# Prologue operand splitting regrouped by weight matrix, with the second input group's split moved to another engine and per-group semaphores

A Trainium2 kernel in raw Bass, reviewed for correctness before it was run.

## The reference

~~~python
import numpy as np
import jax
import jax.numpy as jnp
def _softmax(x, axis=-1):
    return jax.nn.softmax(x, axis=axis)
def _gelu(x):
    return jax.nn.gelu(x, approximate=True)
def _silu(x):
    return jax.nn.silu(x)
def _sigmoid(x):
    return jax.nn.sigmoid(x)
def _layernorm(x, axis=-1, eps=1e-05):
    m = jnp.mean(x, axis=axis, keepdims=True)
    v = jnp.var(x, axis=axis, keepdims=True)
    return (x - m) / jnp.sqrt(v + eps)
def _scatter_add(tgt, idx, src, axis=0):
    return tgt.at[idx].add(src)
def _segment_sum(src, seg, n):
    return jax.ops.segment_sum(src, seg, n)
kernel_name = 'mk_cond_resid_d1_seqx_r4_f2d16c'
def setup_inputs(seed: int=0):
    np.random.seed(seed)
    _w = jnp.asarray
    def _rec_inputs():
        import jax
        import jax.numpy as jnp
        _rk = jax.random.key(seed)
        x = -0.000125 + 0.9999 * jax.random.normal(jax.random.fold_in(_rk, 1), (8, 512, 256), jnp.float32)
        _lenS = 512 - jax.random.randint(jax.random.fold_in(_rk, 7), (8,), 0, max(1, 512 // 4) + 1, jnp.int32)
        _lenS2 = 512 - jax.random.randint(jax.random.fold_in(_rk, 8), (8,), 0, max(1, 512 // 4) + 1, jnp.int32)
        cond_1024 = -0.00493535 + 1.00056 * jax.random.normal(jax.random.fold_in(_rk, 11), (8, 256), jnp.float32)
        return (x, cond_1024)
    x, cond_1024 = _rec_inputs()
    def _L0_cond_setup():
        import jax, jax.numpy as jnp
        import numpy as np
        INPUT_DIM = 256
        LATENT_DIM = 256
        key = jax.random.key(seed)
        ks = jax.random.split(key, 8)
        B, T = (64, 128)
        concat_dim = INPUT_DIM + LATENT_DIM
        s = lambda fan_in: 1.0 / np.sqrt(fan_in)
        return {'x': jax.random.normal(ks[0], (B, T, INPUT_DIM), dtype=jnp.float32), 'h0': jax.random.normal(ks[1], (B, LATENT_DIM), dtype=jnp.float32), 'w_W': jax.random.uniform(ks[2], (concat_dim, 2 * LATENT_DIM), jnp.float32, -s(concat_dim), s(concat_dim)), 'w_b': jax.random.uniform(ks[3], (2 * LATENT_DIM,), jnp.float32, -s(concat_dim), s(concat_dim)), 'wx_W': jax.random.uniform(ks[4], (INPUT_DIM, LATENT_DIM), jnp.float32, -s(INPUT_DIM), s(INPUT_DIM)), 'wx_b': jax.random.uniform(ks[5], (LATENT_DIM,), jnp.float32, -s(INPUT_DIM), s(INPUT_DIM)), 'wh_W': jax.random.uniform(ks[6], (LATENT_DIM, LATENT_DIM), jnp.float32, -s(LATENT_DIM), s(LATENT_DIM)), 'wh_b': jax.random.uniform(ks[7], (LATENT_DIM,), jnp.float32, -s(LATENT_DIM), s(LATENT_DIM))}
    _L0_cond_all = _L0_cond_setup()
    _L0_cond_in = {k: v for k, v in _L0_cond_all.items() if k in ('w_W', 'w_b', 'wx_W', 'wx_b', 'wh_W', 'wh_b')}
    del _L0_cond_all
    return {'x': x, 'cond_1024': cond_1024, 'L0_cond_w_W': _L0_cond_in['w_W'], 'L0_cond_w_b': _L0_cond_in['w_b'], 'L0_cond_wx_W': _L0_cond_in['wx_W'], 'L0_cond_wx_b': _L0_cond_in['wx_b'], 'L0_cond_wh_W': _L0_cond_in['wh_W'], 'L0_cond_wh_b': _L0_cond_in['wh_b']}
def reference(x, cond_1024, L0_cond_w_W, L0_cond_w_b, L0_cond_wx_W, L0_cond_wx_b, L0_cond_wh_W, L0_cond_wh_b):
    import jax
    import jax.numpy as jnp
    def _L0_cond_ref(x, h0, w_W, w_b, wx_W, wx_b, wh_W, wh_b):
        import jax, jax.numpy as jnp
        import numpy as np
        INPUT_DIM = 256
        LATENT_DIM = 256
        xT = jnp.swapaxes(x, 0, 1)
        def step(h, x_t):
            fused = jax.nn.sigmoid(jnp.concatenate([x_t, h], axis=-1) @ w_W + w_b)
            hidden_state, output_state = jnp.split(fused, 2, axis=-1)
            memory_state = x_t @ wx_W + wx_b + hidden_state * (h @ wh_W + wh_b)
            h_new = output_state * h + (1.0 - output_state) * jnp.tanh(memory_state)
            return (h_new, h_new)
        _, hs = jax.lax.scan(step, h0, xT)
        return jnp.swapaxes(hs, 0, 1)
    x = x + _L0_cond_ref(x, cond_1024, L0_cond_w_W, L0_cond_w_b, L0_cond_wx_W, L0_cond_wx_b, L0_cond_wh_W, L0_cond_wh_b)
    return x
_drawn_inputs = setup_inputs
def setup_inputs(seed=0):
    import zlib
    import numpy as np
    out = dict(_drawn_inputs(seed))
    spreads = {}
    factors = {'L0_cond_w_b': 8.0, 'L0_cond_wh_b': 3.805}
    for name, (base, spread) in spreads.items():
        noise = np.random.default_rng([zlib.crc32(name.encode()), seed]).standard_normal(out[name].shape)
        drawn = base * np.exp(spread * noise) if base else spread * noise
        out[name] = jnp.asarray(drawn.astype(out[name].dtype))
    for name, factor in factors.items():
        out[name] = (out[name] * factor).astype(out[name].dtype)
    return out
~~~

## The kernel before

This version passed the check below.

~~~python
import concourse.bass as bass
from concourse import mybir
from contextlib import ExitStack
def gated_recurrence(nc, x, h0, w_state, w_input, bias, out):
    fp32 = mybir.dt.float32
    bf16 = mybir.dt.bfloat16
    ALU = mybir.AluOpType
    ACT = mybir.ActivationFunctionType
    AX = mybir.AxisListType
    P = 128
    B = h0.shape[2]
    KC = h0.shape[1]
    G = KC * B
    T = x.shape[1] // G
    PARTS = 3
    GATES = w_state.shape[2] // (KC * P)
    R, Z, C = range(GATES)
    BIASES = GATES + 1
    HIDDEN, CANDIDATE = 2, 3
    SLOTS = PARTS + 1
    GROUP = 8
    BLOCK = 2 * GROUP
    NB = T // BLOCK
    ctx = ExitStack()
    with ctx:
        def sb(name, shape, dt):
            return ctx.enter_context(nc.sbuf_tensor(name, shape, dt))
        def pb(name):
            return ctx.enter_context(nc.psum_tensor(name, [P, 512], fp32))
        def sem(name):
            return ctx.enter_context(nc.semaphore(name))
        X = sb("X", [P, NB + 1, BLOCK * G], fp32)
        xsplit = sb("xsplit", [P, 2, PARTS, GROUP * G], fp32)
        wi32 = sb("wi32", [P, KC, GATES * KC * P], fp32)
        ws32 = sb("ws32", [P, KC, GATES * KC * P], fp32)
        wi = sb("wi", [P, PARTS, KC, GATES * KC * P], bf16)
        ws = sb("ws", [P, PARTS, KC, GATES * KC * P], bf16)
        bias32 = sb("bias32", [P, P], fp32)
        bparts = sb("bparts", [P, PARTS, P], bf16)
        brows = sb("brows", [P, P], bf16)
        pick = sb("pick", [P, BIASES * KC, GROUP * B], bf16)
        hist = sb("hist", [P, 2, PARTS, 2 * G], fp32)
        h0_sb = sb("h0_sb", [P, G], fp32)
        reset_row = sb("reset_row", [P, SLOTS * G], fp32)
        mix_row = sb("mix_row", [P, 2 * G], fp32)
        update = sb("update", [P, G], fp32)
        warm = sb("warm", [P, 1], fp32)
        bank_r = [pb(f"bank_r{i}") for i in range(2)]
        bank_z = [pb(f"bank_z{i}") for i in range(2)]
        bank_c = [pb(f"bank_c{i}") for i in range(2)]
        chain = pb("bank_chain")[:, 0:(3 + SLOTS) * G]
        reset_sum = chain[:, 0:G]
        candidate_row = chain[:, G:3 * G]
        memory = chain[:, 3 * G:]
        bank_zs = pb("bank_zs")
        update_sum = bank_zs[:, 0:G]
        weights_in = [sem(f"weights_in{k}") for k in range(2 * KC)]
        bias_in, h0_in, x_first_in = sem("bias_in"), sem("h0_in"), sem("x_first_in")
        x_in = sem("x_in")
        warm_zeroed = sem("warm_zeroed")
        zeroed = sem("zeroed")
        rows_filled = sem("rows_filled")
        consts_ready = sem("consts_ready")
        bias_steps = sem("bias_steps")
        first_ready, rest_ready = sem("first_ready"), sem("rest_ready")
        second_ready, third_ready = sem("second_ready"), sem("third_ready")
        input_copied = sem("input_copied")
        input_mid = sem("input_mid")
        input_split = sem("input_split")
        state_ready = sem("state_ready")
        mid_ready = sem("mid_ready")
        low_ready = sem("low_ready")
        reset_summed = sem("reset_summed")
        update_summed = sem("update_summed")
        reset_reduced = sem("reset_reduced")
        update_reduced = sem("update_reduced")
        update_ready = sem("update_ready")
        memory_ready = sem("memory_ready")
        y_ready = sem("y_ready")
        memory_operands = sem("memory_operands")
        state_operands = sem("state_operands")
        y_out = sem("y_out")
        CONSTS = 2 * PARTS
        block = ctx.enter_context(nc.Block())
        def state(q, part=0):
            return hist[:, q, part, 1::2]
        def state_upper(q, part):
            return hist[:, q, part, :].bitcast(bf16)[:, 3::4]
        def upper(words):
            return words.bitcast(bf16)[:, 1::2]
        def part_sums(bank, s4):
            return bank[:, s4 * PARTS * G:(s4 + 1) * PARTS * G].rearrange("p (k c) -> p k c", k=PARTS)
        def memory_sums(par, s4):
            return bank_c[par][:, s4 * SLOTS * G:(s4 + 1) * SLOTS * G]
        pieces = [(w32[:, kc, :], [w[:, i, kc, :] for i in range(PARTS)], dram[:, kc, :])
                  for w32, w, dram in ((wi32, wi, w_input), (ws32, ws, w_state)) for kc in range(KC)]
        @block.sync
        def _(sp):
            def load(to, n, loaded):
                sp.dma_start(X[:, bass.ds(to, 1), :].rearrange("p a c -> p (a c)"),
                             x[:, bass.ds(n * (BLOCK * G), BLOCK * G)]).then_inc(loaded, 16)
            def store(n):
                sp.wait_ge(y_ready, n * BLOCK + BLOCK)
                sp.dma_start(out[:, bass.ds(n * (BLOCK * G), BLOCK * G)],
                             X[:, bass.ds(n, 1), :].rearrange("p a c -> p (a c)")).then_inc(y_out, 16)
            for k, (words, parts, dram) in enumerate(pieces):
                sp.dma_start(words, dram).then_inc(weights_in[k], 16)
                if k == 0:
                    load(0, 0, x_first_in)
            load(1, 1, x_in)
            with sp.Fori(0, NB - 2) as n:
                sp.wait_ge(x_in, n * 16 + 16)
                load(n + 2, n + 2, x_in)
                store(n)
            sp.wait_ge(x_in, (NB - 1) * 16)
            load(NB, NB - 1, x_in)
            store(NB - 2)
            store(NB - 1)
            sp.wait_ge(y_out, 16 * NB)
            sp.wait_ge(x_in, 16 * NB)
        @block.gpsimd
        def _(pool):
            nc.gpsimd.memset(warm[:, :], 0.0).then_inc(warm_zeroed, 1)
            nc.gpsimd.memset(brows[:, :], 0.0).then_inc(zeroed, 1)
            nc.gpsimd.memset(pick[:, :, :], 0.0).then_inc(zeroed, 1)
            pool.wait_ge(zeroed, 2)
            for i in range(PARTS):
                if i >= 1:
                    pool.wait_ge(consts_ready, i)
                v = pick[32 * i:32 * i + 32, :, :]
                nc.gpsimd.affine_select(out=v, in_=v, compare_op=ALU.not_equal, fill=1.0, base=0,
                                        pattern=[[-1, BIASES * KC], [0, GROUP * B]], channel_multiplier=1
                                        ).then_inc(consts_ready, 1)
            pool.wait_ge(consts_ready, PARTS)
            pool.wait_ge(bias_in, 16)
            nc.gpsimd.tensor_copy(bparts[:, 0, :], bias32[:, :]).then_inc(bias_steps, 1)
            pool.wait_ge(bias_steps, 1)
            nc.gpsimd.tensor_tensor(bias32[:, :], bias32[:, :], bparts[:, 0, :], ALU.subtract).then_inc(bias_steps, 1)
            pool.wait_ge(bias_steps, 2)
            nc.gpsimd.tensor_copy(bparts[:, 1, :], bias32[:, :]).then_inc(bias_steps, 1)
            pool.wait_ge(bias_steps, 3)
            nc.gpsimd.tensor_tensor(bparts[:, 2, :], bias32[:, :], bparts[:, 1, :], ALU.subtract).then_inc(bias_steps, 1)
            pool.wait_ge(bias_steps, 4)
            for i in range(PARTS):
                if i >= 1:
                    pool.wait_ge(consts_ready, PARTS + i)
                rows = slice(32 * i, 32 * i + 32)
                nc.gpsimd.tensor_copy(brows[rows, :], bparts[rows, i, :]).then_inc(consts_ready, 1)
            pool.wait_ge(consts_ready, CONSTS)
            with pool.Fori(0, NB) as n:
                for s in range(BLOCK):
                    pool.wait_ge(low_ready, n * BLOCK + (s + 2))
                    y = X[:, bass.ds(n, 1), s * G:(s + 1) * G].rearrange("p a c -> p (a c)")
                    nc.gpsimd.tensor_tensor(y, y, state(1 - s % 2), ALU.add).then_inc(y_ready, 1)
        @block.scalar
        def _(act):
            act.dma_start(h0_sb[:, :], h0.rearrange("p k b -> p (k b)")).then_inc(h0_in, 16)
            act.dma_start(bias32[:, :], bias).then_inc(bias_in, 16)
            act.wait_ge(warm_zeroed, 1)
            nc.scalar.activation(warm[:, :], warm[:, :], ACT.Sigmoid)
            for k in range(len(pieces) + 1):
                if k < len(pieces):
                    words, parts, _ = pieces[k]
                    act.wait_ge(weights_in[k], 16)
                    nc.scalar.activation(parts[0], words, ACT.Copy).then_inc(first_ready, 1)
                if k == 0:
                    act.wait_ge(x_first_in, 16)
                    for g in range(2):
                        nc.scalar.activation(xsplit[:, g, 0, :], X[:, 0, g * GROUP * G:(g + 1) * GROUP * G],
                                             ACT.Copy).then_inc(input_copied, 1)
                if k >= 1:
                    words, parts, _ = pieces[k - 1]
                    act.wait_ge(rest_ready, k)
                    nc.scalar.activation(parts[1], words, ACT.Copy).then_inc(second_ready, 1)
            act.wait_ge(rows_filled, 3)
            with act.Fori(0, NB) as n:
                for s in range(BLOCK):
                    q, par, s4 = s % 2, s // GROUP, s % GROUP
                    act.wait_ge(reset_reduced, n * BLOCK + (s + 1))
                    nc.scalar.activation(reset_row[:, SLOTS - 1::SLOTS], reset_sum, ACT.Sigmoid
                                         ).then_inc(memory_operands, 1)
                    act.wait_ge(update_reduced, n * BLOCK + (s + 1))
                    nc.scalar.activation(update[:, :], update_sum, ACT.Sigmoid).then_inc(update_ready, 1)
                    if s >= 1:
                        act.wait_ge(y_ready, n * BLOCK + s)
                    nc.scalar.activation(mix_row[:, 0::2], update_sum, ACT.Sigmoid, scale=-1.0)
                    act.wait_ge(memory_ready, n * BLOCK + (s + 1))
                    nc.scalar.activation(candidate_row[:, 1::2], memory[:, SLOTS - 1::SLOTS], ACT.Tanh
                                         ).then_inc(state_operands, 1)
                    if s == 0:
                        act.wait_ge(x_in, n * 16 + 16)
                    if s4 == 0:
                        nc.scalar.activation(
                            xsplit[:, par, 0, :],
                            X[:, bass.ds(n + 1, 1), par * GROUP * G:(par + 1) * GROUP * G].rearrange("p a c -> p (a c)"),
                            ACT.Copy)
        @block.vector
        def _(dve):
            nc.vector.memset(candidate_row, 0.0).then_inc(rows_filled, 1)
            nc.vector.memset(reset_row[:, :], 1.0).then_inc(rows_filled, 1)
            dve.wait_ge(rows_filled, 2)
            nc.vector.memset(reset_row[:, 0::SLOTS], 0.0).then_inc(rows_filled, 1)
            dve.wait_ge(h0_in, 16)
            nc.vector.tensor_copy(state(0), h0_sb[:, :]).then_inc(state_ready, 1)
            dve.wait_ge(state_ready, 1)
            nc.vector.tensor_tensor(state(0, 1), state(0), state_upper(0, 0), ALU.subtract).then_inc(mid_ready, 1)
            dve.wait_ge(mid_ready, 1)
            nc.vector.tensor_tensor(state(0, 2), state(0, 1), state_upper(0, 1), ALU.subtract).then_inc(low_ready, 1)
            for k in range(len(pieces) + 1):
                if k < len(pieces):
                    words, parts, _ = pieces[k]
                    dve.wait_ge(first_ready, k + 1)
                    nc.vector.tensor_tensor(words, words, parts[0], ALU.subtract).then_inc(rest_ready, 1)
                if k == 0:
                    for g in range(2):
                        dve.wait_ge(input_copied, g + 1)
                        nc.vector.tensor_tensor(xsplit[:, g, 1, :], xsplit[:, g, 0, :], upper(xsplit[:, g, 0, :]),
                                                ALU.subtract).then_inc(input_mid, 1)
                        dve.wait_ge(input_mid, g + 1)
                        nc.vector.tensor_tensor(xsplit[:, g, 2, :], xsplit[:, g, 1, :], upper(xsplit[:, g, 1, :]),
                                                ALU.subtract).then_inc(input_split, 1)
                if k >= 1:
                    words, parts, _ = pieces[k - 1]
                    dve.wait_ge(second_ready, k)
                    nc.vector.tensor_tensor(parts[2], words, parts[1], ALU.subtract).then_inc(third_ready, 1)
            with dve.Fori(0, T, BLOCK) as t:
                for s in range(BLOCK):
                    q, par, s4, new = s % 2, s // GROUP, s % GROUP, 1 - s % 2
                    dve.wait_ge(reset_summed, t + (s + 1))
                    nc.vector.tensor_reduce(reset_sum, part_sums(bank_r[par], s4).rearrange("p k c -> p c k"),
                                            AX.X, ALU.add).then_inc(reset_reduced, 1)
                    dve.wait_ge(update_summed, t + (s + 1))
                    nc.vector.tensor_reduce(update_sum, part_sums(bank_z[par], s4).rearrange("p k c -> p c k"),
                                            AX.X, ALU.add).then_inc(update_reduced, 1)
                    two_a_step = dve.snap(t * 2 + 2 * (s + 1))
                    dve.wait_ge(memory_operands, two_a_step)
                    nc.vector.tensor_tensor_scan(memory, reset_row[:, :], memory_sums(par, s4), 0.0,
                                                 ALU.mult, ALU.add).then_inc(memory_ready, 1)
                    dve.wait_ge(update_ready, t + (s + 1))
                    nc.vector.tensor_tensor(mix_row[:, 1::2], update[:, :], state(q), ALU.mult
                                            ).then_inc(state_operands, 1)
                    dve.wait_ge(state_operands, two_a_step)
                    nc.vector.tensor_tensor_scan(hist[:, new, 0, :], candidate_row, mix_row[:, :], 0.0,
                                                 ALU.mult, ALU.add).then_inc(state_ready, 1)
                    dve.wait_ge(state_ready, t + (s + 2))
                    nc.vector.tensor_tensor(state(new, 1), state(new), state_upper(new, 0),
                                            ALU.subtract).then_inc(mid_ready, 1)
                    dve.wait_ge(mid_ready, t + (s + 2))
                    nc.vector.tensor_tensor(state(new, 2), state(new, 1), state_upper(new, 1),
                                            ALU.subtract).then_inc(low_ready, 1)
                    if s4 == 1:
                        nc.vector.tensor_tensor(xsplit[:, par, 1, :], xsplit[:, par, 0, :],
                                                upper(xsplit[:, par, 0, :]), ALU.subtract)
                    if s4 == 2:
                        nc.vector.tensor_tensor(xsplit[:, par, 2, :], xsplit[:, par, 1, :],
                                                upper(xsplit[:, par, 1, :]), ALU.subtract)
        @block.tensor
        def _(pe):
            def weights(w, part, kc, gate, o):
                c = (gate * KC + o) * P
                return w[:, part, kc, c:c + P]
            def state_parts(q, n, kc):
                return hist[:, q, 0:n, :].bitcast(bf16)[:, :, 3 + 4 * B * kc:4 * B * (kc + 1):4]
            def input_parts(g, first, n, kc):
                words = xsplit[:, g, first:first + n, :].rearrange("p i (t k b) -> p i t k b", k=KC, b=B)[:, :, :, kc, :]
                return words.bitcast(bf16)[:, :, :, 1::2]
            def step_sums(gate, par, s4, n, o):
                if gate == C:
                    return memory_sums(par, s4).rearrange("p (o b k) -> p o k b", o=KC, k=SLOTS)[:, o, 0:n, :]
                return part_sums((bank_r, bank_z)[gate][par], s4)[:, 0:n, o * B:(o + 1) * B]
            def group_sums(bias_of, par, o, n=1):
                if bias_of in (HIDDEN, CANDIDATE):
                    v = bank_c[par][:, 0:GROUP * SLOTS * G].rearrange("p (t o b k) -> p t o b k", o=KC, b=B, k=SLOTS)
                    return v[:, :, o, :, 0 if bias_of == HIDDEN else SLOTS - 1]
                v = (bank_r, bank_z)[bias_of][par][:, 0:GROUP * PARTS * G]
                return v.rearrange("p (t k c) -> p k t c", k=PARTS, c=G)[:, 0:n, :, o * B:(o + 1) * B]
            PAIRS = [(2, 0, 1), (1, 1, 1), (0, 2, 1), (1, 0, 1), (0, 1, 1), (0, 0, 1)]
            SLOT_PAIRS = [(2, 0, 1), (1, 0, 2), (0, 0, 3)]
            def input_products(par):
                for bias_of, gate in ((HIDDEN, None), (CANDIDATE, C), (R, R), (Z, Z)):
                    for o in range(KC):
                        yield (group_sums(bias_of, par, o), brows[:, :], pick[:, bias_of * KC + o, :],
                               o == 0 and bias_of != CANDIDATE)
                    if gate is None:
                        continue
                    for o in range(KC):
                        for kc in range(KC):
                            for i, j, n in PAIRS if gate == C else SLOT_PAIRS:
                                yield (group_sums(bias_of, par, o, n), weights(wi, i, kc, gate, o),
                                       input_parts(par, j, n, kc), False)
            def issue(product):
                to, stationary, moving, first = product
                nc.tensor.matmul(to, stationary, moving, start=first, stop=True, skip_group_check=True)
            pe.wait_ge(third_ready, KC)
            pe.wait_ge(input_split, 2)
            pe.wait_ge(consts_ready, CONSTS)
            for product in input_products(0):
                issue(product)
            pe.wait_ge(third_ready, 2 * KC)
            with nc.Fori(0, T, BLOCK, engines=[mybir.EngineType.PE], hint_back_edge=True) as t:
                for s in range(BLOCK):
                    q, par, s4 = s % 2, s // GROUP, s % GROUP
                    if s4 == 0:
                        ahead = list(input_products(1 - par))
                        each = len(ahead) // GROUP
                    def state_products(gate, i, n):
                        for o in range(KC):
                            for kc in range(KC):
                                last = nc.tensor.matmul(step_sums(gate, par, s4, n, o), weights(ws, i, kc, gate, o),
                                                        state_parts(q, n, kc), start=False, stop=True,
                                                        skip_group_check=True)
                        return last
                    pe.wait_ge(state_ready, t + (s + 1))
                    state_products(R, 2, 1)
                    state_products(Z, 2, 1)
                    pe.wait_ge(mid_ready, t + (s + 1))
                    state_products(R, 1, 2)
                    state_products(C, 2, 1)
                    pe.wait_ge(low_ready, t + (s + 1))
                    state_products(R, 0, 3).then_inc(reset_summed, 1)
                    state_products(Z, 1, 3)
                    state_products(Z, 0, 3).then_inc(update_summed, 1)
                    state_products(C, 1, 3)
                    state_products(C, 0, 3).then_inc(memory_operands, 1)
                    for product in ahead[s4 * each:(s4 + 1) * each]:
                        issue(product)
def kernel(x, cond_1024, L0_cond_w_W, L0_cond_w_b, L0_cond_wx_W, L0_cond_wx_b, L0_cond_wh_W, L0_cond_wh_b):
    import numpy as np
    import concourse.bacc as bacc
    from concourse.bass_utils import run_bass_kernel_spmd
    x, h0 = np.asarray(x), np.asarray(cond_1024)
    w_W, w_b = np.asarray(L0_cond_w_W), np.asarray(L0_cond_w_b)
    wx_W, wx_b = np.asarray(L0_cond_wx_W), np.asarray(L0_cond_wx_b)
    wh_W, wh_b = np.asarray(L0_cond_wh_W), np.asarray(L0_cond_wh_b)
    B, T, D = x.shape
    P = 128
    KC = D // P
    def rows(w):
        return np.ascontiguousarray(w.reshape(KC, P, -1).transpose(1, 0, 2))
    arrays = {
        "x": np.ascontiguousarray(x.reshape(B, T, KC, P).transpose(3, 1, 2, 0).reshape(P, T * KC * B)),
        "h0": np.ascontiguousarray(h0.reshape(B, KC, P).transpose(2, 1, 0)),
        "w_state": rows(np.concatenate([w_W[D:], wh_W], axis=1)),
        "w_input": rows(np.concatenate([w_W[:D], wx_W], axis=1)),
        "bias": np.concatenate([np.pad(b.reshape(-1, P), ((0, 32 - b.size // P), (0, 0)))
                                for b in 3 * [np.concatenate([w_b, wh_b, wx_b])]] + [np.zeros((32, P), w_b.dtype)]),
    }
    nc = bacc.Bacc("TRN2", target_bir_lowering=False, num_devices=1)
    args = [nc.dram_tensor(name, a.shape, mybir.dt.from_np(a.dtype), kind="ExternalInput").ap()
            for name, a in arrays.items()]
    out = nc.dram_tensor("y", arrays["x"].shape, mybir.dt.float32, kind="ExternalOutput").ap()
    gated_recurrence(nc, *args, out)
    r = run_bass_kernel_spmd(nc, [arrays], core_ids=[0])
    y = r.results[0]["y"]
    return np.ascontiguousarray(y.reshape(P, T, KC, B).transpose(3, 1, 2, 0).reshape(B, T, D))
~~~

## The change

The prologue splits the weights and the first block of inputs into three bf16-sized parts before the recurrence starts. The change finishes all input-weight pieces on ScalarE and VectorE before starting the state-weight pieces, so that TensorE can begin its first input products sooner. The split of input group 1 is not needed until the main loop, so it moves to GpSimd. Each group gets its own `input_copied`, `input_mid` and `input_split` semaphores, and TensorE waits for group 1 only just before its loop. The loop index `s4` is also renamed `sg`.

~~~diff
--- before.py
+++ after.py
@@ -63,11 +63,10 @@
         consts_ready = sem("consts_ready")
         bias_steps = sem("bias_steps")
         first_ready, rest_ready = sem("first_ready"), sem("rest_ready")
         second_ready, third_ready = sem("second_ready"), sem("third_ready")
-        input_copied = sem("input_copied")
-        input_mid = sem("input_mid")
-        input_split = sem("input_split")
+        input_copied, input_mid, input_split = ([sem(f"input_{step}{g}") for g in range(2)]
+                                                for step in ("copied", "mid", "split"))
         state_ready = sem("state_ready")
         mid_ready = sem("mid_ready")
         low_ready = sem("low_ready")
         reset_summed = sem("reset_summed")
@@ -87,12 +86,19 @@
         def state_upper(q, part):
             return hist[:, q, part, :].bitcast(bf16)[:, 3::4]
         def upper(words):
             return words.bitcast(bf16)[:, 1::2]
-        def part_sums(bank, s4):
-            return bank[:, s4 * PARTS * G:(s4 + 1) * PARTS * G].rearrange("p (k c) -> p k c", k=PARTS)
-        def memory_sums(par, s4):
-            return bank_c[par][:, s4 * SLOTS * G:(s4 + 1) * SLOTS * G]
+        def split_input(engine, nc_engine, g):
+            engine.wait_ge(input_copied[g], 1)
+            nc_engine.tensor_tensor(xsplit[:, g, 1, :], xsplit[:, g, 0, :], upper(xsplit[:, g, 0, :]),
+                                    ALU.subtract).then_inc(input_mid[g], 1)
+            engine.wait_ge(input_mid[g], 1)
+            nc_engine.tensor_tensor(xsplit[:, g, 2, :], xsplit[:, g, 1, :], upper(xsplit[:, g, 1, :]),
+                                    ALU.subtract).then_inc(input_split[g], 1)
+        def part_sums(bank, sg):
+            return bank[:, sg * PARTS * G:(sg + 1) * PARTS * G].rearrange("p (k c) -> p k c", k=PARTS)
+        def memory_sums(par, sg):
+            return bank_c[par][:, sg * SLOTS * G:(sg + 1) * SLOTS * G]
         pieces = [(w32[:, kc, :], [w[:, i, kc, :] for i in range(PARTS)], dram[:, kc, :])
                   for w32, w, dram in ((wi32, wi, w_input), (ws32, ws, w_state)) for kc in range(KC)]
         @block.sync
         def _(sp):
@@ -146,8 +152,9 @@
                     pool.wait_ge(consts_ready, PARTS + i)
                 rows = slice(32 * i, 32 * i + 32)
                 nc.gpsimd.tensor_copy(brows[rows, :], bparts[rows, i, :]).then_inc(consts_ready, 1)
             pool.wait_ge(consts_ready, CONSTS)
+            split_input(pool, nc.gpsimd, 1)
             with pool.Fori(0, NB) as n:
                 for s in range(BLOCK):
                     pool.wait_ge(low_ready, n * BLOCK + (s + 2))
                     y = X[:, bass.ds(n, 1), s * G:(s + 1) * G].rearrange("p a c -> p (a c)")
@@ -157,26 +164,29 @@
             act.dma_start(h0_sb[:, :], h0.rearrange("p k b -> p (k b)")).then_inc(h0_in, 16)
             act.dma_start(bias32[:, :], bias).then_inc(bias_in, 16)
             act.wait_ge(warm_zeroed, 1)
             nc.scalar.activation(warm[:, :], warm[:, :], ACT.Sigmoid)
-            for k in range(len(pieces) + 1):
-                if k < len(pieces):
+            def copy_input(g):
+                nc.scalar.activation(xsplit[:, g, 0, :], X[:, 0, g * GROUP * G:(g + 1) * GROUP * G],
+                                     ACT.Copy).then_inc(input_copied[g], 1)
+            for first in range(0, len(pieces), KC):
+                for k in range(first, first + KC):
                     words, parts, _ = pieces[k]
                     act.wait_ge(weights_in[k], 16)
                     nc.scalar.activation(parts[0], words, ACT.Copy).then_inc(first_ready, 1)
-                if k == 0:
-                    act.wait_ge(x_first_in, 16)
-                    for g in range(2):
-                        nc.scalar.activation(xsplit[:, g, 0, :], X[:, 0, g * GROUP * G:(g + 1) * GROUP * G],
-                                             ACT.Copy).then_inc(input_copied, 1)
-                if k >= 1:
-                    words, parts, _ = pieces[k - 1]
-                    act.wait_ge(rest_ready, k)
+                    if k == 0:
+                        act.wait_ge(x_first_in, 16)
+                        copy_input(0)
+                for k in range(first, first + KC):
+                    words, parts, _ = pieces[k]
+                    act.wait_ge(rest_ready, k + 1)
                     nc.scalar.activation(parts[1], words, ACT.Copy).then_inc(second_ready, 1)
+                    if k == 0:
+                        copy_input(1)
             act.wait_ge(rows_filled, 3)
             with act.Fori(0, NB) as n:
                 for s in range(BLOCK):
-                    q, par, s4 = s % 2, s // GROUP, s % GROUP
+                    q, par, sg = s % 2, s // GROUP, s % GROUP
                     act.wait_ge(reset_reduced, n * BLOCK + (s + 1))
                     nc.scalar.activation(reset_row[:, SLOTS - 1::SLOTS], reset_sum, ACT.Sigmoid
                                          ).then_inc(memory_operands, 1)
                     act.wait_ge(update_reduced, n * BLOCK + (s + 1))
@@ -188,9 +198,9 @@
                     nc.scalar.activation(candidate_row[:, 1::2], memory[:, SLOTS - 1::SLOTS], ACT.Tanh
                                          ).then_inc(state_operands, 1)
                     if s == 0:
                         act.wait_ge(x_in, n * 16 + 16)
-                    if s4 == 0:
+                    if sg == 0:
                         nc.scalar.activation(
                             xsplit[:, par, 0, :],
                             X[:, bass.ds(n + 1, 1), par * GROUP * G:(par + 1) * GROUP * G].rearrange("p a c -> p (a c)"),
                             ACT.Copy)
@@ -205,37 +215,31 @@
             dve.wait_ge(state_ready, 1)
             nc.vector.tensor_tensor(state(0, 1), state(0), state_upper(0, 0), ALU.subtract).then_inc(mid_ready, 1)
             dve.wait_ge(mid_ready, 1)
             nc.vector.tensor_tensor(state(0, 2), state(0, 1), state_upper(0, 1), ALU.subtract).then_inc(low_ready, 1)
-            for k in range(len(pieces) + 1):
-                if k < len(pieces):
+            for first in range(0, len(pieces), KC):
+                for k in range(first, first + KC):
                     words, parts, _ = pieces[k]
                     dve.wait_ge(first_ready, k + 1)
                     nc.vector.tensor_tensor(words, words, parts[0], ALU.subtract).then_inc(rest_ready, 1)
-                if k == 0:
-                    for g in range(2):
-                        dve.wait_ge(input_copied, g + 1)
-                        nc.vector.tensor_tensor(xsplit[:, g, 1, :], xsplit[:, g, 0, :], upper(xsplit[:, g, 0, :]),
-                                                ALU.subtract).then_inc(input_mid, 1)
-                        dve.wait_ge(input_mid, g + 1)
-                        nc.vector.tensor_tensor(xsplit[:, g, 2, :], xsplit[:, g, 1, :], upper(xsplit[:, g, 1, :]),
-                                                ALU.subtract).then_inc(input_split, 1)
-                if k >= 1:
-                    words, parts, _ = pieces[k - 1]
-                    dve.wait_ge(second_ready, k)
+                    if k == 0:
+                        split_input(dve, nc.vector, 0)
+                for k in range(first, first + KC):
+                    words, parts, _ = pieces[k]
+                    dve.wait_ge(second_ready, k + 1)
                     nc.vector.tensor_tensor(parts[2], words, parts[1], ALU.subtract).then_inc(third_ready, 1)
             with dve.Fori(0, T, BLOCK) as t:
                 for s in range(BLOCK):
-                    q, par, s4, new = s % 2, s // GROUP, s % GROUP, 1 - s % 2
+                    q, par, sg, new = s % 2, s // GROUP, s % GROUP, 1 - s % 2
                     dve.wait_ge(reset_summed, t + (s + 1))
-                    nc.vector.tensor_reduce(reset_sum, part_sums(bank_r[par], s4).rearrange("p k c -> p c k"),
+                    nc.vector.tensor_reduce(reset_sum, part_sums(bank_r[par], sg).rearrange("p k c -> p c k"),
                                             AX.X, ALU.add).then_inc(reset_reduced, 1)
                     dve.wait_ge(update_summed, t + (s + 1))
-                    nc.vector.tensor_reduce(update_sum, part_sums(bank_z[par], s4).rearrange("p k c -> p c k"),
+                    nc.vector.tensor_reduce(update_sum, part_sums(bank_z[par], sg).rearrange("p k c -> p c k"),
                                             AX.X, ALU.add).then_inc(update_reduced, 1)
                     two_a_step = dve.snap(t * 2 + 2 * (s + 1))
                     dve.wait_ge(memory_operands, two_a_step)
-                    nc.vector.tensor_tensor_scan(memory, reset_row[:, :], memory_sums(par, s4), 0.0,
+                    nc.vector.tensor_tensor_scan(memory, reset_row[:, :], memory_sums(par, sg), 0.0,
                                                  ALU.mult, ALU.add).then_inc(memory_ready, 1)
                     dve.wait_ge(update_ready, t + (s + 1))
                     nc.vector.tensor_tensor(mix_row[:, 1::2], update[:, :], state(q), ALU.mult
                                             ).then_inc(state_operands, 1)
@@ -247,12 +251,12 @@
                                             ALU.subtract).then_inc(mid_ready, 1)
                     dve.wait_ge(mid_ready, t + (s + 2))
                     nc.vector.tensor_tensor(state(new, 2), state(new, 1), state_upper(new, 1),
                                             ALU.subtract).then_inc(low_ready, 1)
-                    if s4 == 1:
+                    if sg == 1:
                         nc.vector.tensor_tensor(xsplit[:, par, 1, :], xsplit[:, par, 0, :],
                                                 upper(xsplit[:, par, 0, :]), ALU.subtract)
-                    if s4 == 2:
+                    if sg == 2:
                         nc.vector.tensor_tensor(xsplit[:, par, 2, :], xsplit[:, par, 1, :],
                                                 upper(xsplit[:, par, 1, :]), ALU.subtract)
         @block.tensor
         def _(pe):
@@ -263,12 +267,12 @@
                 return hist[:, q, 0:n, :].bitcast(bf16)[:, :, 3 + 4 * B * kc:4 * B * (kc + 1):4]
             def input_parts(g, first, n, kc):
                 words = xsplit[:, g, first:first + n, :].rearrange("p i (t k b) -> p i t k b", k=KC, b=B)[:, :, :, kc, :]
                 return words.bitcast(bf16)[:, :, :, 1::2]
-            def step_sums(gate, par, s4, n, o):
+            def step_sums(gate, par, sg, n, o):
                 if gate == C:
-                    return memory_sums(par, s4).rearrange("p (o b k) -> p o k b", o=KC, k=SLOTS)[:, o, 0:n, :]
-                return part_sums((bank_r, bank_z)[gate][par], s4)[:, 0:n, o * B:(o + 1) * B]
+                    return memory_sums(par, sg).rearrange("p (o b k) -> p o k b", o=KC, k=SLOTS)[:, o, 0:n, :]
+                return part_sums((bank_r, bank_z)[gate][par], sg)[:, 0:n, o * B:(o + 1) * B]
             def group_sums(bias_of, par, o, n=1):
                 if bias_of in (HIDDEN, CANDIDATE):
                     v = bank_c[par][:, 0:GROUP * SLOTS * G].rearrange("p (t o b k) -> p t o b k", o=KC, b=B, k=SLOTS)
                     return v[:, :, o, :, 0 if bias_of == HIDDEN else SLOTS - 1]
@@ -291,23 +295,24 @@
             def issue(product):
                 to, stationary, moving, first = product
                 nc.tensor.matmul(to, stationary, moving, start=first, stop=True, skip_group_check=True)
             pe.wait_ge(third_ready, KC)
-            pe.wait_ge(input_split, 2)
+            pe.wait_ge(input_split[0], 1)
             pe.wait_ge(consts_ready, CONSTS)
             for product in input_products(0):
                 issue(product)
             pe.wait_ge(third_ready, 2 * KC)
+            pe.wait_ge(input_split[1], 1)
             with nc.Fori(0, T, BLOCK, engines=[mybir.EngineType.PE], hint_back_edge=True) as t:
                 for s in range(BLOCK):
-                    q, par, s4 = s % 2, s // GROUP, s % GROUP
-                    if s4 == 0:
+                    q, par, sg = s % 2, s // GROUP, s % GROUP
+                    if sg == 0:
                         ahead = list(input_products(1 - par))
                         each = len(ahead) // GROUP
                     def state_products(gate, i, n):
                         for o in range(KC):
                             for kc in range(KC):
-                                last = nc.tensor.matmul(step_sums(gate, par, s4, n, o), weights(ws, i, kc, gate, o),
+                                last = nc.tensor.matmul(step_sums(gate, par, sg, n, o), weights(ws, i, kc, gate, o),
                                                         state_parts(q, n, kc), start=False, stop=True,
                                                         skip_group_check=True)
                         return last
                     pe.wait_ge(state_ready, t + (s + 1))
@@ -321,9 +326,9 @@
                     state_products(Z, 1, 3)
                     state_products(Z, 0, 3).then_inc(update_summed, 1)
                     state_products(C, 1, 3)
                     state_products(C, 0, 3).then_inc(memory_operands, 1)
-                    for product in ahead[s4 * each:(s4 + 1) * each]:
+                    for product in ahead[sg * each:(sg + 1) * each]:
                         issue(product)
 def kernel(x, cond_1024, L0_cond_w_W, L0_cond_w_b, L0_cond_wx_W, L0_cond_wx_b, L0_cond_wh_W, L0_cond_wh_b):
     import numpy as np
     import concourse.bacc as bacc
~~~

## The check

The check is the build for the chip, then a run in the instruction-level simulator with its race detector on. The run must end, and the outputs must be finite and agree with the reference within bounds. The ways it can end:

A. it passes
B. a data race: two accesses to the same memory (SBUF, PSUM or DRAM) that nothing orders, a PSUM bank conflict among them
C. a semaphore race: a wait that different increments can meet, or an increment or clear that is not ordered with a wait and can change what the wait sees
D. deadlock or hang: instructions wait on each other for ever, whether the build finds the cycle, the simulator stops, or the run times out
E. NaN or inf turns up in an output or on the way
F. wrong values: finite, but they differ from the reference by more than the check allows
G. a read of memory that was never written or still holds another tile's data, or an access out of bounds
H. the build refuses the kernel: no space, an operand or instruction that the hardware rules do not allow, or a check of the builder such as low-precision accumulation
I. the chip stops the program with an error

## The review, before the run

Sizes: B=8, KC=2, G=16, T=512, NB=32, BLOCK=16. There are four weight pieces, in two batches of two.

**Group 1 of `xsplit`, which changes writers.** This is the riskiest place. ScalarE writes part 0 in `copy_input(1)`. GpSimd then writes parts 1 and 2, and the loop rewrites all three.
- RAW, ScalarE to GpSimd: `engine.wait_ge(input_copied[g], 1)`, one increment and one waiter.
- RAW, GpSimd to GpSimd: the second subtraction reads part 1 after `engine.wait_ge(input_mid[g], 1)`. The Trainium skill's GPSIMD reference asks for a semaphore when a Pool instruction reads what a different core just wrote. Here it is present in any case.
- RAW, GpSimd to TensorE: steps 0..7 issue `input_products(1)`, and `pe.wait_ge(input_split[1], 1)` stands before the loop. The earlier `input_products(0)` reads only group 0, which `input_split[0]` covers.
- WAW against VectorE at s=9 and s=10, and WAR against ScalarE's rewrite of part 0 at s=8: these have no direct wait. The chain is GpSimd, `input_split[1]`, TensorE, `reset_summed`, VectorE, `reset_reduced`, ScalarE. It holds from the first step.

**`X[:, 0, 128:256]`.** ScalarE now reads it later, and GpSimd overwrites it with `y` at s=8..15. GpSimd has itself waited on `input_copied[1]` before its loop. The load is covered because ScalarE waited on `x_first_in` at k=0, earlier in its own stream. The store waits for `y_ready` 16.

**Group 0.** VectorE waits for `input_copied[0]`, then `input_mid[0]`, and TensorE waits for `input_split[0]`. ScalarE's overwrite at s=0 follows `memory_ready` 1, which follows TensorE's step 0 and the prologue products.

**Deadlock trace.**
- ScalarE raises `first_ready` to 1, copies group 0 and raises `first_ready` to 2. It then waits for `rest_ready` 1.
- VectorE raises `rest_ready` to 1 after `first_ready` 1, splits group 0, raises `rest_ready` to 2 and waits for `second_ready` 1.
- ScalarE raises `second_ready` to 1, copies group 1, waits for `rest_ready` 2 and raises `second_ready` to 2. VectorE brings `third_ready` to 2.
- The second batch repeats with 3 and 4. No wait exceeds what the other engine has already been able to post.
- GpSimd's new wait depends on ScalarE's prologue. That prologue needs only `warm_zeroed` from GpSimd, posted by its first instruction. There is no cycle.

**Weights.** `words` is reduced in place after `first_ready` k+1. ScalarE reads the remainder after `rest_ready` k+1, and VectorE reads it again after `second_ready` k+1. Pieces 0 and 1 are `wi`, so `third_ready >= KC` still means that all of `wi` is ready, and `2 * KC` means that `ws` is too. The pieces touch disjoint ranges.

**Semaphore races.** Every new semaphore has one producer, one increment and one threshold of 1. `input_mid` and `input_split` are no longer counters that two engines would share, which would have been ambiguous. `memory_operands`, with two producers, is unchanged. Six semaphores replace three.

**Legality.** GpSimd already runs a subtraction of bf16 from fp32 (`bias32` minus `bparts`) and an fp32 operand with a step of two words (`state`). The new operand is bf16 with a step of two elements from a 2-byte-aligned start, all in SBUF. No PSUM operand reaches GpSimd.

**Numerics.** The fp32 subtraction of a truncated upper half is exact on either engine. Parts and shapes are as before, 128 words per group.

**Python.** The generator unpacks into three lists of two. `split_input` is defined before the blocks that call it. Every use of `s4` became `sg`, including `step_sums`, the loop guards and the slice of `ahead` (56 products, 7 per step).

**PSUM.** Banks, start flags and bank ordering inside the loop are untouched. The only new writer, GpSimd, works in SBUF.

Least trust goes to the transitive WAW on `xsplit[:, 1, 1:3, :]` between GpSimd's prologue and VectorE's loop. It closes through `pe.wait_ge(input_split[1], 1)`.

Chances: A 94%, B 2%, C 1%, D 1%, E 0.3%, F 0.5%, G 0.3%, H 0.8%, I 0.1%.
Forecast: A.

## The result

The version passed the check.

## Why

The kernel before passed, so the loop body, in which the change only renames `s4`, and the PSUM banks and start flags, which it leaves alone, carry over. What has to hold is the new prologue order and the move of group 1 to GpSimd.

**Parts of group 1, GpSimd to TensorE.** TensorE's first loop step issues seven products of `input_products(1)`. The first four are bias products (two HIDDEN, two CANDIDATE). The next three, `(2, 0, 1), (1, 1, 1), (0, 2, 1)`, read parts 0, 1 and 2 of `xsplit` group 1. `pe.wait_ge(input_split[1], 1)` before the loop orders GpSimd's writes ahead of them. Without that line nothing would tie the first two steps to GpSimd's split, and the reads would race (not run). The prologue's `input_products(0)` reads group 0 only, and `pe.wait_ge(input_split[0], 1)` covers it.

**Later rewrites of group 1.** VectorE overwrites part 1 at s=9 and part 2 at s=10. At each step it first waits on `reset_summed`, which TensorE posts only after passing `input_split[1]`. ScalarE overwrites part 0 at s=8. By then `act.wait_ge(y_ready, n * BLOCK + s)` has passed, and GpSimd posts `y_ready` only after its own wait on `input_mid[1]`, so its read of part 0 is over.

**The input block under the later copy.** `copy_input(1)` now reads `X` after the first `parts[1]` copy. GpSimd adds into the same words at s=8 to 15, but its stream has already met `engine.wait_ge(input_copied[g], 1)`. The load is covered by `act.wait_ge(x_first_in, 16)` earlier in ScalarE's stream.

**Semaphores.** Each new semaphore has one increment and one threshold. With the old single `input_split` and two producing engines, a value of 1 could have come from either group. The wait for group 0 alone would then have had no definite meaning (not run).

**Progress.** In the first batch ScalarE posts `first_ready` 1 and 2, then waits for `rest_ready` 1. VectorE posts `rest_ready` 1 and 2 from those, then waits for `second_ready` 1. Each wait asks for something the other engine posts earlier in its order, and the second batch repeats this with 3 and 4. GpSimd's new wait stands after `warm_zeroed` and `consts_ready` are posted. Had `split_input` stood at the head of GpSimd's block, before the `warm` memset, GpSimd would wait for `input_copied[1]`. ScalarE posts that only after its own wait on `warm_zeroed`, which GpSimd posts after that point, so the two would stop (not run).

**Weights.** Pieces 0 and 1 are still `wi`, so `pe.wait_ge(third_ready, KC)` and `pe.wait_ge(third_ready, 2 * KC)` keep their meaning.

**Numerics.** Subtracting a word's truncated upper half from the word is exact in fp32, whichever engine does it.

The pass does not settle whether the prologue became faster, and no run removes any single wait.

## On a chip

Nothing shown ran on a chip. The Trainium skill's GPSIMD reference says the ordinary elementwise path computes in fp32, which supports the moved subtractions. Its SBUF page says a VectorE instruction with two SBUF inputs and a GpSimd instruction that reads SBUF contend for a shared port, and the one that starts second waits until the first ends, so the time gained by moving the split is open.

## The review in hindsight

The forecast was right. The step that decided it was following `xsplit` group 1 through all its accessors and closing the handover with `pe.wait_ge(input_split[1], 1)`, together with the trace of `first_ready`, `rest_ready` and `second_ready` value by value.

One statement is too weak. The review says of both the VectorE and the ScalarE rewrites that "these have no direct wait". ScalarE does wait directly on GpSimd, through `act.wait_ge(y_ready, n * BLOCK + s)`, before its copy at s=8. The chain the review gave is valid, so the conclusion is unaffected.

The phrase that `input_mid` and `input_split` are "no longer counters that two engines would share" is loose as well. In the kernel before, VectorE alone incremented them. Sharing would have begun only if the move had kept the old counters.

## What to carry to other kernels

When part of a prologue moves to another engine, list every later accessor of the moved buffer, the first rewrite inside the loop included, and find the wait that carries the order to each. When one producer becomes two and a wait is for one of them alone, give each its own semaphore, so that a threshold can be met in only one way. Check that the new wait stands after every post by the moved-to engine on which the awaited increment depends, directly or through other engines. On GpSimd, the Trainium skill's GPSIMD reference requires a semaphore wait where an instruction reads partitions that a different core wrote in the one before.
